# A change to a kernel

A Trainium2 kernel in Tile for eight cores. Each change is traced through the code before it is run; then its result is given, and at the end why.

## The inputs

From the reference program:

~~~python
kernel_name = 'mk_seq_postln_d1_jaxref_r4_cd425a'
~~~

The reference program's inputs, by name, type and shape, before any split over the cores:

~~~text
L0_attn_x: bfloat16 [8, 512, 256]
L0_attn_ln_w: bfloat16 [2, 256]
L0_attn_ln_b: bfloat16 [2, 256]
L0_attn_in_proj_w: bfloat16 [2, 1160, 256]
L0_attn_conv_w: bfloat16 [2, 640, 4]
L0_attn_conv_b: bfloat16 [2, 640]
L0_attn_dt_bias: bfloat16 [2, 8]
L0_attn_A_log: bfloat16 [2, 8]
L0_attn_D: bfloat16 [2, 8]
L0_attn_rms_w: bfloat16 [2, 512]
L0_attn_out_proj_w: bfloat16 [2, 256, 512]
L0_ffn_gate_w: bfloat16 [256, 8]
L0_ffn_gate_b: bfloat16 [8]
L0_ffn_w1: bfloat16 [8, 256, 2048]
L0_ffn_b1: bfloat16 [8, 2048]
L0_ffn_w2: bfloat16 [8, 1024, 256]
L0_ffn_b2: bfloat16 [8, 256]
~~~

## The kernel

This version passes the check below.

~~~python
import concourse.bass as bass
from concourse import mybir
from concourse import replica_groups as rg
F32 = mybir.dt.float32
F16 = mybir.dt.float16
BF16 = mybir.dt.bfloat16
ALU = mybir.AluOpType
ACT = mybir.ActivationFunctionType
EPS = 1e-5
CAP = 192
PRIO = 400
def input_shard_spec():
    return {"L0_attn_x": (("core_a", "core_b", "hbm"), None, None)}
def kernel(tc, ins, outs):
    nc = tc.nc
    V, S, G, T = nc.vector, nc.scalar, nc.gpsimd, nc.tensor
    out = outs[0]
    P = 128
    x_d = ins["L0_attn_x"]
    from contextlib import ExitStack
    with ExitStack() as es:
        cst = es.enter_context(tc.sbuf_pool(name="cst", bufs=1))
        sm = es.enter_context(tc.sbuf_pool(name="sm", bufs=2))
        aes = ExitStack()
        aw = aes.enter_context(tc.sbuf_pool(name="aw", bufs=1))
        wp = aes.enter_context(tc.sbuf_pool(name="wp", bufs=1))
        wk2 = aes.enter_context(tc.sbuf_pool(name="wk2", bufs=2))
        wk4 = aes.enter_context(tc.sbuf_pool(name="wk4", bufs=4))
        wk3 = aes.enter_context(tc.sbuf_pool(name="wk3", bufs=3))
        psM = aes.enter_context(tc.psum_pool(name="psM", bufs=2))
        psE = aes.enter_context(tc.psum_pool(name="psE", bufs=2))
        psS = aes.enter_context(tc.psum_pool(name="psS", bufs=1))
        xb = cst.tile([P, 4, 256], BF16, name="xb")
        nc.sync.dma_start(xb[:], x_d[0].rearrange("(c p) d -> p c d", p=P))
        wn, wdt, won = [], [], []
        rows = aw.tile([26, P], BF16, name="rows")
        cwr = aw.tile([10, 512], BF16, name="cwr")
        dtbr = aw.tile([1, 16], BF16, name="dtbr")
        AD = aw.tile([P, 2, 16], BF16, name="AD")
        def load_w(l):
            w_d = ins["L0_attn_in_proj_w"]
            wn.append(wp.tile([P, 9, 256], BF16, name=f"wn{l}"))
            wdt.append(wp.tile([8, 256], BF16, name=f"wdt{l}"))
            won.append(wp.tile([P, 2, 512], BF16, name=f"won{l}"))
            nc.sync.dma_start(wn[l][:, 4:9, :], w_d[l, 512:1152, :].rearrange("(j p) d -> p j d", p=P))
            nc.sync.dma_start(wdt[l][:], w_d[l, 1152:1160, :])
            nc.sync.dma_start(wn[l][:, 0:4, :], w_d[l, 0:512, :].rearrange("(j p) d -> p j d", p=P))
            nc.sync.dma_start(won[l][:], ins["L0_attn_out_proj_w"][l].rearrange("(j p) d -> p j d", p=P))
        nc.scalar.dma_start(rows[10:14, :], ins["L0_attn_ln_w"][:, :].rearrange("l (j p) -> (l j) p", p=P))
        nc.scalar.dma_start(rows[14:18, :], ins["L0_attn_ln_b"][:, :].rearrange("l (j p) -> (l j) p", p=P))
        nc.scalar.dma_start(rows[0:10, :], ins["L0_attn_conv_b"][:, :].rearrange("l (j p) -> (l j) p", p=P))
        nc.scalar.dma_start(rows[18:26, :], ins["L0_attn_rms_w"][:, :].rearrange("l (j p) -> (l j) p", p=P))
        nc.gpsimd.dma_start(cwr[:], ins["L0_attn_conv_w"][:, :, :].rearrange("l (j p) k -> (l j) (p k)", p=P))
        load_w(0)
        nc.gpsimd.dma_start(dtbr[:], ins["L0_attn_dt_bias"][:, :].rearrange("(o l) h -> o (l h)", o=1))
        nc.gpsimd.dma_start(AD[:, 0, :], ins["L0_attn_A_log"][:, :].flatten().partition_broadcast(P))
        nc.gpsimd.dma_start(AD[:, 1, :], ins["L0_attn_D"][:, :].flatten().partition_broadcast(P))
        load_w(1)
        gwb = cst.tile([P, 2, 8], BF16, name="gwb")
        nc.sync.dma_start(gwb[:], ins["L0_ffn_gate_w"][:, :].rearrange("(k p) e -> p k e", p=P))
        gbb = cst.tile([1, 8], BF16, name="gbb")
        nc.sync.dma_start(gbb[:], ins["L0_ffn_gate_b"][:].rearrange("(o e) -> o e", o=1))
        b1b = cst.tile([P, P], BF16, name="b1b")
        nc.sync.dma_start(b1b[:], ins["L0_ffn_b1"][:, :].rearrange("e (j p) -> (e j) p", p=P))
        b2b = cst.tile([8, 256], BF16, name="b2b")
        nc.sync.dma_start(b2b[:], ins["L0_ffn_b2"][:, :])
        w1s, w2s = [], []
        def load_expert(e, pool):
            w = pool.tile([P, 2, 2048], BF16, name=f"w1_{e}")
            nc.sync.dma_start(w[:], ins["L0_ffn_w1"][e].rearrange("(k p) f -> p k f", p=P))
            w1s.append(w)
            w = pool.tile([P, 8, 256], BF16, name=f"w2_{e}")
            nc.sync.dma_start(w[:], ins["L0_ffn_w2"][e].rearrange("(k p) f -> p k f", p=P))
            w2s.append(w)
        for e in range(6):
            load_expert(e, cst)
        nc.scalar.preload_act_table_set("natural_log_exp_and_others")
        wz = cst.tile([P, 256], F16, name="wz")
        V.memset(wz[:], 1.0)
        ones = cst.tile([P, P], F16, name="ones")
        V.memset(ones[:], 1.0)
        nhalf = cst.tile([P, 4], F32, name="nhalf")
        V.memset(nhalf[:], -0.5)
        epsT = cst.tile([P, 1], F32, name="epsT")
        V.memset(epsT[:], EPS)
        def sel(nm, op, pat, base, cm, dt=F16):
            t = cst.tile([P, P], dt, name=nm)
            G.affine_select(out=t[:], in_=ones[:], pattern=pat, compare_op=op, fill=0.0, base=base, channel_multiplier=cm)
            return t
        identb = sel("identb", ALU.is_equal, [[-1, P]], 0, 1, BF16)
        ident = sel("ident", ALU.is_equal, [[-1, P]], 0, 1)
        tri_inc = sel("tri_inc", ALU.is_ge, [[1, P]], 0, -1)
        tri_gt = sel("tri_gt", ALU.is_gt, [[-1, P]], 0, 1)
        tri_lt = sel("tri_lt", ALU.is_gt, [[1, P]], 0, -1)
        iotai = cst.tile([P, CAP], mybir.dt.int32, name="iotai")
        G.iota(iotai[:], pattern=[[1, CAP]], base=1, channel_multiplier=0)
        iota = cst.tile([P, CAP], F16, name="iota")
        G.tensor_copy(iota[:], iotai[:])
        gw = cst.tile([P, 2, 8], F16, name="gw")
        G.tensor_copy(gw[:], gwb[:])
        b1 = cst.tile([P, 8, 16], F32, name="b1")
        b2 = cst.tile([8, 256], F16, name="b2")
        G.tensor_copy(b2[:], b2b[:])
        vec = aw.tile([P, 26], F32, name="vec")
        cwf = aw.tile([P, 4, 10], F32, name="cwf")
        Aneg = aw.tile([P, 16], F32, name="Aneg")
        Dp = aw.tile([P, 2, 4], F32, name="Dp")
        BTs = []
        for i in range(2):
            t = aw.tile([P, 256], F16, name=f"BT{i}")
            V.memset(t[64:128, :], 0.0)
            BTs.append(t)
        pres = []
        for l in range(2):
            t = aw.tile([P, 5, 516], F16, name=f"pre{l}")
            V.memset(t[:, :, 0:4], 0.0)
            pres.append(t)
        WT = [aw.tile([P, 2, 1160], F16, name=f"WT{l}") for l in range(2)]
        WoT = [aw.tile([P, 4, 256], F16, name=f"WoT{l}") for l in range(2)]
        dconv = [aw.tile([P, 5, 4, P], F16, name=f"dconv{l}") for l in range(2)]
        dD = [aw.tile([P, 4, P], F16, name=f"dD{l}") for l in range(2)]
        def warm(ps, n, rhs=None):
            for _ in range(n):
                T.matmul(ps[:, 256:512], wz[:, 0:128], wz[:] if rhs is None else rhs, start=False, stop=True, skip_group_check=True)
        def prep_vec():
            ps = psM.tile([P, 26], BF16, name="mm", tag="mm")
            T.transpose(ps[:], rows[:], identb[0:26, 0:26])
            V.tensor_copy(vec[:], ps[:])
        def prep_cw():
            ps = psM.tile([P, 4, 10], BF16, name="mm", tag="mm")
            for k in range(4):
                T.transpose(ps[:, k, :], cwr[:].rearrange("r (p k) -> r k p", k=4)[:, k, :], identb[0:10, 0:10])
            V.tensor_copy(cwf[:], ps[:])
        def prep_b1():
            ps = psM.tile([P, P], BF16, name="mm", tag="mm")
            T.transpose(ps[:], b1b[:], identb[:])
            V.tensor_copy(b1[:].rearrange("p e j -> p (e j)"), ps[:])
        def prep_AD():
            S.activation(Aneg[:], AD[:, 0, :], ACT.Exp)
            G.tensor_scalar(Aneg[:], Aneg[:], -1.0, None, ALU.mult)
            for l in range(2):
                for hh in range(2):
                    G.tensor_copy(Dp[64 * hh:64 * hh + 64, l, :], AD[64 * hh:64 * hh + 64, 1, :].rearrange("p (l q two) -> p l q two", l=2, two=2)[:, l, :, hh])
        def prep_xbc(l):
            for k in range(2):
                ps = psM.tile([P, 5, P], BF16, name="mm", tag="mm")
                for j in range(5):
                    T.transpose(ps[:, j, :], wn[l][:, 4 + j, k * P:(k + 1) * P], identb[:])
                S.copy(WT[l][:, k, 512:1152], ps[:].rearrange("p a b -> p (a b)"))
            ps = psM.tile([P, 2, 8], BF16, name="mm", tag="mm")
            for k in range(2):
                T.transpose(ps[:, k, :], wdt[l][:, k * P:(k + 1) * P], identb[0:8, 0:8])
            S.copy(WT[l][:, :, 1152:1160], ps[:])
        def prep_z(l):
            for k in range(2):
                ps = psM.tile([P, 4, P], BF16, name="mm", tag="mm")
                for j in range(4):
                    T.transpose(ps[:, j, :], wn[l][:, j, k * P:(k + 1) * P], identb[:])
                S.copy(WT[l][:, k, 0:512], ps[:].rearrange("p a b -> p (a b)"))
        def prep_o(l):
            ps = psM.tile([P, 4, 256], BF16, name="mm", tag="mm")
            for j in range(4):
                for m in range(2):
                    T.transpose(ps[:, j, m * P:(m + 1) * P], won[l][:, m, j * P:(j + 1) * P], identb[:])
            for j in range(4):
                V.tensor_scalar(WoT[l][:, j, :], ps[:, j, :], vec[:, 18 + 4 * l + j:19 + 4 * l + j], None, ALU.mult)
        def prep_dconv(l, eng):
            for j in (4, 0, 1, 2, 3):
                for k in range(4):
                    eng.tensor_scalar(dconv[l][:, j, k, :], ident[:], cwf[:, k, 5 * l + j:5 * l + j + 1], None, ALU.mult)
        def prep_dD(l, eng):
            for j in range(4):
                eng.tensor_scalar(dD[l][:, j, :], ident[:], Dp[:, l, j:j + 1], None, ALU.mult)
        x1T = cst.tile([P, 2, 512], F16, name="x1T")
        hn = [cst.tile([P, 4, 256], F32, name=f"hn{l}") for l in range(2)]
        hx = cst.tile([P, 4, 256], F32, name="hx")
        hs = [xb, hn[0]]
        res = [xb, hx]
        x1h = cst.tile([P, 4, 256], F16, name="x1h")
        Ps0 = cst.tile([P, 4, 2 * CAP], F16, name="Ps0")
        xg0 = cst.tile([P, 2, 2 * CAP], F16, name="xg0")
        gmv = cst.tile([P, 4, 2], F32, name="gmv")
        grs = cst.tile([P, 4], F32, name="grs")
        lg = cst.tile([P, 4, 8], F32, name="lg")
        m8 = cst.tile([P, 4, 8], F32, name="m8")
        mk = cst.tile([P, 4, 8], F16, name="mk")
        posm = cst.tile([P, 4, 8], F32, name="posm")
        posB = cst.tile([P, 4, 8], F32, name="posB")
        st = {}
        def ln2(src, c0, dst, tag, pool):
            bs = sm.tile([P, 2, 6], F32, name="bs" + tag)
            mv = sm.tile([P, 2, 2], F32, name="mv" + tag)
            rs = sm.tile([P, 2], F32, name="rs" + tag)
            for c in range(2):
                V.bn_stats(bs[:, c, :], src[:, c0 + c, :])
                V.bn_aggr(mv[:, c, :], bs[:, c, :])
            if pool:
                V.tensor_scalar(rs[:], mv[:, :, 1], EPS, None, ALU.add)
                G.tensor_tensor(rs[:], rs[:], nhalf[:, 0:2], ALU.pow)
            else:
                S.activation(rs[:], mv[:, :, 1], ACT.Ln, bias=epsT[:])
                S.activation(rs[:], rs[:], ACT.Exp, scale=-0.5)
            for c in range(2):
                V.tensor_scalar(dst(c), src[:, c0 + c, :], mv[:, c, 0:1], rs[:, c:c + 1], ALU.subtract, ALU.mult)
        def A_steps(l, g):
            D = st[(l, g)] = {}
            hps, hpt = (psE, "pe") if (l, g) == (1, 1) else (psM, "mm")
            c0 = 2 * g
            def a0():
                u = D["u"] = wk2.tile([P, 2, 256], F16, name="u")
                ln2(hs[l], c0, lambda c: u[:, c, :], "a", (l, g) == (1, 1))
            def a1():
                uT = D["uT"] = wk2.tile([P, 2, 256], F16, name="uT")
                pst = hps.tile([P, 4, 2, P], F16, name=hpt, tag=hpt)
                ps = pst[:, 0:2]
                if l + g == 1:
                    for k in range(6):
                        T.transpose(pst[:, 3, 1, :], ident[:], ident[:])
                for k in range(2):
                    for c in range(2):
                        T.transpose(ps[:, k, c, :], D["u"][:, c, k * P:(k + 1) * P], ident[:])
                for k in range(2):
                    w, b = vec[:, 10 + 2 * l + k:11 + 2 * l + k], vec[:, 14 + 2 * l + k:15 + 2 * l + k]
                    if (k == 0 and (l, g) != (1, 0)) or (l, g) == (1, 1):
                        V.tensor_scalar(uT[:, k, :], ps[:, k].rearrange("p c t -> p (c t)"), w, b, ALU.mult, ALU.add)
                    else:
                        S.activation(uT[:, k, :], ps[:, k].rearrange("p c t -> p (c t)"), ACT.Identity, bias=b, scale=w)
            def a2():
                pst = psS.tile([P, 512], F32, name="sm", tag="sm")
                ps = pst[:, 0:16].rearrange("p (c h) -> p c h", c=2)
                for c in range(2):
                    T.matmul(ps[:, c, :], ones[0:1, :], dtbr[:, 8 * l:8 * l + 8], start=(c == 0), stop=False, skip_group_check=True)
                    for k in range(2):
                        T.matmul(ps[:, c, :], D["uT"][:, k, c * P:(c + 1) * P], WT[l][:, k, 1152:1160], start=False, stop=(k == 1), skip_group_check=True)
                D["pdt"] = ps
            def a2s():
                ps = D["pdt"]
                ab = sm.tile([P, 2, 8], F32, name="ab")
                S.activation(ab[:], ps, ACT.Abs)
                S.activation(ab[:], ab[:], ACT.Exp, scale=-1.0)
                S.activation(ab[:], ab[:], ACT.Ln, bias=1.0)
                dt = D["dt"] = wk2.tile([P, 2, 8], F32, name="dt")
                V.scalar_tensor_tensor(dt[:], ps, 0.0, ab[:], ALU.max, ALU.add)
                dA = sm.tile([P, 2, 8], F32, name="dA")
                V.tensor_tensor(dA[:], dt[:], Aneg[:, 8 * l:8 * l + 8].unsqueeze(1).broadcast_to([P, 2, 8]), ALU.mult)
                dAh = D["dAh"] = wk2.tile([P, 2, 8], F16, name="dAh")
                V.tensor_scalar(dAh[:], dA[:], -30000.0, None, ALU.max)
                Wt = D["Wt"] = [wk3.tile([P, 8, P], F16, name="Wt") for _ in range(2)]
                for c in range(2):
                    for eng, o in ((V, slice(0, 4)), (V if (l, g, c) == (1, 1, 0) else G, slice(4, 8))):
                        eng.tensor_tensor(Wt[c][:, o], tri_inc[:].unsqueeze(1).broadcast_to([P, 4, P]),
                                          dAh[:, c, o].unsqueeze(2).broadcast_to([P, 4, P]), ALU.mult)
            def a3(js):
                def f():
                    ps = hps.tile([P, 2, 256], F32, name=hpt, tag=hpt)
                    n = len(js)
                    for i, j in enumerate(js):
                        for k in range(2):
                            T.matmul(ps[:, i, :], WT[l][:, k, 512 + j * P:512 + (j + 1) * P], D["uT"][:, k, :], start=(i == 0 and k == 0), stop=(k == 1), skip_group_check=True)
                    (S.copy if js[0] == 0 or l == 1 else V.tensor_copy)(pres[l][:, js[0]:js[0] + n, 4 + 256 * g:260 + 256 * g], ps[:, 0:n, :])
                return f
            def a4():
                ps = psS.tile([P, 2, 8], F32, name="sm", tag="sm")
                T.matmul(ps[:].rearrange("p c h -> p (c h)"), tri_gt[:], D["dAh"][:].rearrange("p c h -> p (c h)"), start=True, stop=True)
                de = D["de"] = wk2.tile([P, 2, 8], F16, name="de")
                S.activation(de[:], ps[:], ACT.Exp)
                D["L"] = [wk4.tile([P, 8, P], F16, name="L") for _ in range(2)]
                D["E"] = wk2.tile([P, 2, 4, P], F16, name="E")
                D["El"] = wk2.tile([P, 2, 4, 1], F32, name="El")
            def a5(c, q):
                def f():
                    ps = psE.tile([P, 4, P], F32, name="pe", tag="pe")
                    T.matmul(ps[:], tri_gt[:], D["Wt"][c][:, 4 * q:4 * q + 4, :], start=True, stop=True)
                    S.activation(D["L"][c][:, 4 * q:4 * q + 4, :], ps[:], ACT.Exp)
                return f
            def a5e(c):
                def f():
                    ps = psE.tile([P, 4, P], F32, name="pe", tag="pe")
                    for hh in range(2):
                        T.matmul(ps[64 * hh:64 * hh + 64], ones[:, 0:64], D["Wt"][c][:].rearrange("p (q two) t -> p q two t", two=2)[:, :, hh, :], start=True, stop=True, skip_group_check=True)
                    S.activation(D["E"][:, c], ps[:], ACT.Exp)
                    S.activation(D["El"][:, c], ps[:, :, P - 1:P], ACT.Exp)
                return f
            def a6(js):
                def f():
                    if js[0] == 4:
                        D["xT"] = wk2.tile([P, 4, 256], F16, name="xT")
                        D["CC"] = wk2.tile([P, 256], F16, name="CC")
                        D["BT"] = BTs[g]
                    ps = psE.tile([P, 2, 256], F32, name="pe", tag="pe") if js[0] == 2 and (l == 0 or g == 1) else psM.tile([P, 2, 256], F32, name="mm", tag="mm")
                    for i, j in enumerate(js):
                        for k in range(4):
                            T.matmul(ps[:, i, :], dconv[l][:, j, k, :], pres[l][:, j, 256 * g + 1 + k:256 * g + 257 + k], start=(i == 0 and k == 0), stop=(k == 3), skip_group_check=True)
                    for i, j in enumerate(js):
                        cb = vec[:, 5 * l + j:5 * l + j + 1]
                        if j < 4:
                            S.activation(D["xT"][:, j, :], ps[:, i, :], ACT.Silu, bias=cb)
                        else:
                            S.activation(D["BT"][0:64, :], ps[0:64, i, :], ACT.Silu, bias=cb[0:64])
                            S.activation(D["CC"][64:128, :], ps[64:128, i, :], ACT.Silu, bias=cb[64:128])
                            (G if (l, g) == (1, 0) else V).tensor_copy(D["CC"][0:64, :], D["CC"][64:128, :])
                return f
            def a7(jp):
                def f():
                    if jp == 0:
                        D["zs"] = wk2.tile([P, 4, 256], F16, name="zs")
                    ps = psM.tile([P, 2, 256], F32, name="mm", tag="mm")
                    for i in range(2):
                        j = 2 * jp + i
                        for k in range(2):
                            T.matmul(ps[:, i, :], WT[l][:, k, j * P:(j + 1) * P], D["uT"][:, k, :], start=(i == 0 and k == 0), stop=(k == 1), skip_group_check=True)
                    S.activation(D["zs"][:, 2 * jp:2 * jp + 2, :], ps[:], ACT.Silu)
                return f
            def hp(f):
                def g():
                    with tc.high_priority(offset=PRIO):
                        f()
                return g
            H = dict(ln=hp(a0), uT=hp(a1), dt=hp(a2), sp=hp(a2s), p4=a3((4,)), p01=a3((0, 1)), p23=a3((2, 3)), de=a4)
            C = dict(L=[a5(0, 0), a5(0, 1), a5(1, 0), a5(1, 1)], E=[a5e(0), a5e(1)], bc=a6((4,)), x=[a6((0, 1)), a6((2, 3))], z=[a7(0), a7(1)])
            return H, C
        def B_pre(l, g):
            D = st[(l, g)]
            def p0():
                px = psS.tile([P, 2, 4, P], F16, name="px", tag="px")
                for cc in range(2):
                    for j in range(4):
                        T.transpose(px[:, cc, j, :], D["xT"][:, j, cc * P:cc * P + P], ident[:])
                pb = psS.tile([P, 2, P], F16, name="pbt", tag="py" if (l, g) == (1, 0) else "sm")
                for cc in range(2):
                    T.transpose(pb[:, cc, :], D["BT"][:, cc * P:cc * P + P], ident[:])
                xdt = D["xdt"] = wk2.tile([P, 2, 8, 64], F16, name="xdt")
                Bt = D["Bt"] = wk2.tile([P, 2, 64], F16, name="Bt")
                (V.tensor_copy if (l, g) == (1, 0) else S.copy)(Bt[:], pb[:, :, 0:64])
                D["xdd"] = []
                for cc in range(2):
                    V.tensor_tensor(xdt[:, cc], px[:, cc].rearrange("p a (b q) -> p (a b) q", q=64),
                                    D["dt"][:, cc, :].unsqueeze(2).broadcast_to([P, 8, 64]), ALU.mult)
                    if 2 * g + cc < 3:
                        xdd = wk2.tile([P, 8, 64], F16, name="xdd")
                        G.tensor_tensor(xdd[:], xdt[:, cc], D["de"][:, cc, :].unsqueeze(2).broadcast_to([P, 8, 64]), ALU.mult)
                        D["xdd"].append(xdd)
            def p1():
                pg = psE.tile([P, 2, P], F32, name="pe", tag="pe") if (l, g) == (1, 1) else psS.tile([P, 2, P], F32, name="pg", tag="pb")
                for cc in range(2):
                    T.matmul(pg[:, cc, :], D["BT"][:, cc * P:cc * P + P], D["CC"][:, cc * P:cc * P + P], start=(cc == 0), stop=True, skip_group_check=True)
                Gm = wk2.tile([P, 2, P], F16, name="Gm")
                V.tensor_tensor(Gm[:], pg[:], tri_inc[:].unsqueeze(1).broadcast_to([P, 2, P]), ALU.mult)
                D["M"] = []
                for cc in range(2):
                    M = wk2.tile([P, 8, P], F16, name="M")
                    V.tensor_tensor(M[:], D["L"][cc][:], Gm[:, cc, :].unsqueeze(1).broadcast_to([P, 8, P]), ALU.mult)
                    D["M"].append(M)
                    if 2 * g + cc > 0:
                        (V if (l, g) == (1, 1) else G).tensor_tensor(D["E"][:, cc], D["E"][:, cc], D["CC"][:, cc * P:cc * P + P].unsqueeze(1).broadcast_to([P, 4, P]), ALU.mult)
            return [p0, p1]
        def B_steps(l, g, cc):
            D = st[(l, g)]
            c = 2 * g + cc
            cs = slice(cc * P, cc * P + P)
            R = {}
            def b2():
                py = R["py"] = (psE.tile([P, 4, P], F32, name="pe", tag="pe") if (g, cc) == (1, 1) else psS.tile([P, 4, P], F32, name="py", tag="py"))
                for q in range(4):
                    T.matmul(py[:, q, :], dD[l][:, q, :], D["xT"][:, q, cs], start=(q == 0), stop=False, skip_group_check=True)
                if c > 0:
                    S0 = st[(l, "S")]
                    for h in range(8):
                        o = slice((h % 2) * 64, (h % 2) * 64 + 64)
                        T.matmul(py[o, h // 2, :], S0[o, h // 2, :], D["E"][o, cc, h // 2, :], start=False, stop=False, skip_group_check=True)
            def b3():
                py = R["py"]
                for h in range(8):
                    o = (h % 2) * 64
                    T.matmul(py[o:o + 64, h // 2, :], D["xdt"][:, cc, h, :], D["M"][cc][:, h, :], start=False, stop=True, skip_group_check=True)
                if cc == 0:
                    D["yz"] = wk2.tile([P, 4, 256], F16, name="yz")
                def state():
                    if c < 3:
                        pS = psS.tile([P, 4, 64], F32, name="pb", tag="pb")
                        for hh in range(2):
                            T.matmul(pS[64 * hh:64 * hh + 64], D["Bt"][:, cc, :], D["xdd"][cc][:].rearrange("p (q two) x -> p q two x", two=2)[:, :, hh, :], start=True, stop=True, skip_group_check=True)
                        Sn = wk2.tile([P, 4, 64], F16, name="Sn")
                        if c == 0:
                            V.tensor_copy(Sn[:], pS[:])
                        else:
                            tmp = wk2.tile([P, 4, 64], F32, name="tmp")
                            (G if (l, g) == (1, 1) else V).tensor_tensor(tmp[:], st[(l, "S")][:], D["El"][:, cc].broadcast_to([P, 4, 64]), ALU.mult)
                            V.tensor_tensor(Sn[:], pS[:], tmp[:], ALU.add)
                        st[(l, "S")] = Sn
                def prod():
                    V.tensor_tensor(D["yz"][:, :, cs], py[:], D["zs"][:, :, cs], ALU.mult)
                    sq = R["sq"] = wk2.tile([P, 4, P], BF16, name="sq")
                    if (l, g) == (1, 1):
                        S.activation(sq[:], D["yz"][:, :, cs], ACT.Square)
                    else:
                        V.tensor_tensor(sq[:], D["yz"][:, :, cs], D["yz"][:, :, cs], ALU.mult)
                for f in ((prod, state) if (l, g) == (1, 1) else (state, prod)):
                    f()
            def b4():
                pqt = psS.tile([P, 512], F32, name="sm", tag="sm")
                pq = pqt[:, 0:1]
                if (l, g) == (1, 1):
                    warm(pqt, 2)
                for j in range(4):
                    T.matmul(pq, R["sq"][:, j, :], ones[:, 0:1], start=(j == 0), stop=(j == 3), skip_group_check=True)
                rr = sm.tile([P, 1], F32, name="rr")
                V.tensor_scalar(rr[:], pq, 1.0 / 512.0, EPS, ALU.mult, ALU.add)
                G.tensor_tensor(rr[:], rr[:], nhalf[:, 0:1], ALU.pow)
                R["rr"] = rr
            def b5():
                rr = R["rr"]
                po = psS.tile([P, 256], F32, name="pb", tag="pb")
                for j in range(4):
                    T.matmul(po[:], D["yz"][:, j, cs], WoT[l][:, j, :], start=(j == 0), stop=(j == 3))
                V.scalar_tensor_tensor(hn[l][:, c, :], po[:], rr[:], res[l][:, c, :], ALU.mult, ALU.add)
                if l == 0:
                    G.tensor_tensor(hx[:, c, :], hn[0][:, c, :], xb[:, c, :], ALU.add)
            def b45():
                b4()
                b5()
            return [b2, b3, b45, b4, b5]
        def G_steps(c):
            ya = hn[1][:, c, :]
            def ga():
                bs = sm.tile([P, 6], F32, name="gbs")
                V.bn_stats(bs[:], ya)
                V.bn_aggr(gmv[:, c, :], bs[:])
                S.activation(grs[:, c:c + 1], gmv[:, c, 1:2], ACT.Ln, bias=epsT[:])
                S.activation(grs[:, c:c + 1], grs[:, c:c + 1], ACT.Exp, scale=-0.5)
            def gb():
                V.tensor_scalar(x1h[:, c, :], ya, gmv[:, c, 0:1], grs[:, c:c + 1], ALU.subtract, ALU.mult)
            def g1():
                ps = psE.tile([P, 8, P], F16, name="pe", tag="pe")
                for k in range(3 if c < 2 else 8):
                    T.transpose(ps[:, 7, :], ident[:], ident[:])
                for k in range(2):
                    T.transpose(ps[:, k, :], x1h[:, c, k * P:(k + 1) * P], ident[:])
                S.copy(x1T[:, :, c * P:(c + 1) * P], ps[:, 0:2, :])
                pgt = psM.tile([P, 512], F32, name="mm", tag="mm")
                pg = pgt[:, 0:8]
                T.matmul(pg, ones[0:1, :], gbb[:], start=True, stop=False, skip_group_check=True)
                warm(pgt, 2 if c < 2 else 3)
                for k in range(2):
                    T.matmul(pg, x1T[:, k, c * P:(c + 1) * P], gw[:, k, :], start=False, stop=(k == 1), skip_group_check=True)
                st[("pg", c)] = pg
            def g2():
                pg = st[("pg", c)]
                V.max(m8[:, c, :], pg)
                V.tensor_scalar(mk[:, c, :], pg, m8[:, c, 1:2], None, ALU.is_ge)
                if c < 2:
                    V.tensor_copy(lg[:, c, :], pg)
            def g3():
                ppt = psS.tile([P, 512], F32, name="px", tag="px")
                pp = ppt[:, 0:8]
                if c < 2:
                    warm(ppt, 2)
                for i in range(c):
                    T.matmul(pp, ones[:], mk[:, i, :], start=(i == 0), stop=False, skip_group_check=True)
                T.matmul(pp, tri_lt[:], mk[:, c, :], start=(c == 0), stop=True, skip_group_check=True)
                V.scalar_tensor_tensor(posm[:, c, :], pp, 1.0, mk[:, c, :], ALU.add, ALU.mult)
            def g4():
                if c < 2:
                    g3()
                for i in range(2):
                    V.tensor_scalar(Ps0[:, c, i * CAP:(i + 1) * CAP], iota[:], posm[:, c, i:i + 1], None, ALU.is_equal)
                if c == 0:
                    st["gat"] = [psS.tile([P, 512], F32, name="py", tag="py"), psS.tile([P, 512], F32, name="pb", tag="pb")]
                for k in range(2):
                    T.matmul(st["gat"][k][:, 0:2 * CAP], x1h[:, c, k * P:(k + 1) * P], Ps0[:, c, :], start=(c == 0), stop=(c == 3), skip_group_check=True)
                if c == 3:
                    fin = psE.tile([P, 512], F32, name="pe", tag="pe")
                    for n, rhs in ((8, mk[:, 3, :].unsqueeze(1).broadcast_to([P, 16, 8])), (5, Ps0[:, 3, 0:P])):
                        for _ in range(n):
                            T.matmul(fin[:, 0:P], wz[:, 0:P], rhs, start=True, stop=True, skip_group_check=True)
                if c == 3:
                    silu_set()
                    V.tensor_copy(xg0[:, 0, :], st["gat"][0][:, 0:2 * CAP])
                    S.copy(xg0[:, 1, :], st["gat"][1][:, 0:2 * CAP])
                if c > 1:
                    V.tensor_copy(lg[:, c, :], st[("pg", c)])
                if c == 3:
                    V.tensor_copy(posB[:], posm[:])
            return dict(a=ga, b=gb, t=g1, m=g2, s=g3, p=g4)
        def merge(a, b):
            i = 0
            for n, f in enumerate(a):
                f()
                while i < len(b) and (i + 1) * len(a) <= (n + 1) * len(b):
                    b[i]()
                    i += 1
            for f in b[i:]:
                f()
        def exp_set():
            nc.scalar.preload_act_table_set("natural_log_exp_and_others")
        def silu_set():
            nc.scalar.preload_act_table_set("silu_and_others")
        def run(*fs):
            for f in fs:
                f()
        order = tc.manual_schedule(engines={mybir.EngineType.Activation})
        with order:
            (H0, C0), (H1, C1) = A_steps(0, 0), A_steps(0, 1)
            wps = psS.tile([P, 512], F32, name="py", tag="py")
            T.matmul(wps[:], ones[:], wz[:, 0:1].broadcast_to([P, 512]), start=True, stop=True, skip_group_check=True)
            warm(wps, 18)
            H0["ln"]()
            warm(wps, 6, st[(0, 0)]["u"][:, 0, :])
            prep_vec()
            prep_cw()
            H1["ln"]()
            H0["uT"]()
            warm(wps, 6, st[(0, 0)]["uT"][:, 0, :])
            prep_AD()
            prep_xbc(0)
            run(H0["dt"], H0["sp"], H0["p4"], H0["p01"], H0["p23"], H0["de"])
            prep_dconv(0, V)
            prep_dD(0, V)
            run(H1["uT"], *C0["L"][:2], H1["dt"], H1["sp"], *C0["L"][2:], *C0["E"], H1["p4"], H1["p01"], H1["p23"], H1["de"])
            prep_z(0)
            prep_o(0)
            run(*C1["L"], *C1["E"], silu_set, C0["bc"], *C0["x"], *C0["z"])
            Bp, B0, B1 = B_pre(0, 0), B_steps(0, 0, 0), B_steps(0, 0, 1)
            run(Bp[1], Bp[0], C1["bc"], B0[0], C1["x"][0], B0[1], C1["x"][1], B0[2], *C1["z"], exp_set)
            prep_xbc(1)
            run(*B1[:3])
            prep_dconv(1, V)
            prep_dD(1, V)
            (H2, C2), (H3, C3) = A_steps(1, 0), A_steps(1, 1)
            Bp, B0, B1 = B_pre(0, 1), B_steps(0, 1, 0), B_steps(0, 1, 1)
            run(H2["ln"], Bp[0], Bp[1], H2["uT"], B0[0], H2["dt"], H2["sp"], B0[1], H2["p4"], H2["p01"], H2["p23"], H2["de"], B0[2], *B1[:3])
            prep_z(1)
            prep_o(1)
            run(*C2["L"], *C2["E"], silu_set)
            Bp, B0, B1 = B_pre(1, 0), B_steps(1, 0, 0), B_steps(1, 0, 1)
            with tc.manual_schedule(engines={mybir.EngineType.PE, mybir.EngineType.DVE}):
                run(H3["ln"], C2["bc"], C2["x"][0], H3["uT"], C2["x"][1], C2["z"][0], H3["dt"], Bp[1], C2["z"][1])
                run(Bp[0], exp_set, H3["sp"], B0[0], H3["p4"], H3["p01"], H3["p23"], H3["de"], B0[1])
            run(*C3["L"], *C3["E"], silu_set, C3["bc"], B0[2], *B1[:2], *C3["x"])
            prep_b1()
            Bp3, B2, B3 = B_pre(1, 1), B_steps(1, 1, 0), B_steps(1, 1, 1)
            Gs = [G_steps(c) for c in range(4)]
            run(Bp3[0], B1[2], *C3["z"], exp_set)
            run(Bp3[1], Gs[0]["a"])
            G0, G1, G2, G3 = Gs
            with tc.manual_schedule(engines={mybir.EngineType.DVE}):
                run(B2[0], B2[1], G1["a"], G0["b"], B3[0], G1["b"], G0["t"], B3[1], G0["m"], B2[3], G1["t"], B2[4], B3[3], G2["a"], G1["m"], B3[4],
                    G3["a"], G2["b"], G0["p"], G3["b"], G2["t"], G3["t"], G1["p"], G2["m"], G3["m"], G2["s"], G2["p"], G3["s"], G3["p"])
        aes.close()
        wk = es.enter_context(tc.sbuf_pool(name="moe", bufs=1))
        wk2 = es.enter_context(tc.sbuf_pool(name="moe2", bufs=2))
        wk3 = es.enter_context(tc.sbuf_pool(name="moe3", bufs=4))
        psH = es.enter_context(tc.psum_pool(name="psH", bufs=4))
        psG = es.enter_context(tc.psum_pool(name="psG", bufs=2))
        psO = es.enter_context(tc.psum_pool(name="psO", bufs=1))
        for e in (6, 7):
            load_expert(e, wk)
        Ps = [Ps0] + [wk.tile([P, 4, 2 * CAP], F16, name=f"Ps{p}") for p in range(1, 4)]
        Pw = [wk.tile([P, 4, 2 * CAP], F16, name=f"Pw{p}") for p in range(4)]
        def slots(p):
            for c in range(4):
                for i in range(2):
                    e = 2 * p + i
                    V.tensor_scalar(Ps[p][:, c, i * CAP:(i + 1) * CAP], iota[:], posB[:, c, e:e + 1], None, ALU.is_equal)
        def wslots(p):
            for c in range(4):
                for i in range(2):
                    e = 2 * p + i
                    G.tensor_scalar(Pw[p][:, c, i * CAP:(i + 1) * CAP], iota[:], posB[:, c, e:e + 1], Wg[:, c, e:e + 1], ALU.is_equal, ALU.mult)
        acct = [psO.tile([P, 2, 256], F32, name=f"acc{g}") for g in range(2)]
        acc = [acct[c // 2][:, c % 2, :] for c in range(4)]
        xgs, pts, ats, yws = {}, {}, {}, {}
        def gather(p):
            xg = wk2.tile([P, 2, 2 * CAP], F16, name="xg")
            for k in range(2):
                ps = psG.tile([P, 2 * CAP], F32, name="gt", tag="gt")
                for c in range(4):
                    T.matmul(ps[:], x1h[:, c, k * P:(k + 1) * P], Ps[p][:, c, :], start=(c == 0), stop=(c == 3))
                (V.tensor_copy if k == 0 else S.copy)(xg[:, k, :], ps[:])
            xgs[p] = xg
        def ptrans(p):
            pt = wk2.tile([P, 3, 4, P], F16, name="pt")
            for hf in range(2):
                ps = psG.tile([P, 6, P], F16, name="gt", tag="gt")
                for i in range(6):
                    b, c = divmod(hf * 6 + i, 4)
                    T.transpose(ps[:, i, :], Pw[p][:, c, b * P:(b + 1) * P], ident[:])
                (V.tensor_copy if hf == 0 else S.copy)(pt[:].rearrange("p b c t -> p (b c) t")[:, hf * 6:hf * 6 + 6, :], ps[:])
            pts[p] = pt
        def w1(p, i, fs):
            e = 2 * p + i
            if p not in ats:
                ats[p] = wk2.tile([P, 8, 2 * CAP], BF16, name="at")
            o = slice(i * CAP, (i + 1) * CAP)
            for f in fs:
                ps = psH.tile([P, 2, CAP], F32, name="h", tag="h")
                for g in range(2):
                    col = (1 - g) * 1024 + f * P
                    for k in range(2):
                        T.matmul(ps[:, g, :], w1s[e][:, k, col:col + P], xgs[p][:, k, o], start=(g == 0 and k == 0), stop=(k == 1), skip_group_check=True)
                sg = wk3.tile([P, CAP], BF16, name="sg")
                S.activation(sg[:], ps[:, 0, :], ACT.Silu, bias=b1[:, e, 8 + f:9 + f])
                V.scalar_tensor_tensor(ats[p][:, f, o], ps[:, 1, :], b1[:, e, f:f + 1], sg[:], ALU.add, ALU.mult)
        def w2(p, last=False):
            yw = wk2.tile([P, 3, 256], BF16, name="yw")
            at = ats[p]
            for b in range(3):
                ps = psH.tile([P, 256], F32, name="y", tag="h")
                if b == 1:
                    for i in range(2):
                        for f in range(8):
                            T.matmul(ps[64 * i:64 * i + 64, :], at[:, f, P + 64 * i:P + 64 * i + 64], w2s[2 * p + i][:, f, :],
                                     start=(f == 0), stop=(f == 7), skip_group_check=True)
                else:
                    for f in range(8):
                        T.matmul(ps[:], at[:, f, b * P:(b + 1) * P], w2s[2 * p + b // 2][:, f, :], start=(f == 0), stop=(f == 7))
                (V.tensor_copy if b == 1 else S.copy)(yw[:, b, :], ps[:])
            yws[p] = yw
        def scatter(p):
            order = [(b, c) for b in range(3) for c in range(4)]
            if p == 3:
                order = [(0, 0), (0, 1), (1, 0), (1, 1), (0, 2), (2, 0), (2, 1), (0, 3), (1, 2), (1, 3), (2, 2), (2, 3)]
            for b, c in order:
                T.matmul(acc[c], pts[p][:, b, c, :], yws[p][:, b, :], start=False, stop=(p == 3 and b == 2), skip_group_check=True)
        with tc.manual_schedule(engines={mybir.EngineType.PE, mybir.EngineType.Activation, mybir.EngineType.Pool}):
            xgs[0] = xg0
            for c in range(4):
                T.matmul(acc[c], ident[:], x1h[:, c, :], start=(c % 2 == 0), stop=False, skip_group_check=True)
            mid = sm.tile([P, 4, 1], F32, name="mid")
            V.tensor_tensor(mid[:], m8[:, :, 0:1], m8[:, :, 1:2], ALU.add)
            ex = sm.tile([P, 4, 8], F32, name="ex")
            V.scalar_tensor_tensor(ex[:], mid[:].broadcast_to([P, 4, 8]), -0.5, lg[:], ALU.mult, ALU.add)
            S.activation(ex[:], ex[:], ACT.Tanh)
            V.tensor_scalar(ex[:], ex[:], 0.5, 0.5, ALU.mult, ALU.add)
            Wg = sm.tile([P, 4, 8], F32, name="Wg")
            V.tensor_tensor(Wg[:], ex[:], mk[:], ALU.mult)
            Wgh = sm.tile([P, 4, 8], F16, name="Wgh")
            V.tensor_copy(Wgh[:], Wg[:])
            ppt = psG.tile([P, 512], F32, name="pp", tag="gt")
            pp = ppt[:, 0:8]
            for c in range(4):
                T.matmul(pp, ones[:], mk[:, c, :], start=(c == 0), stop=(c == 3), skip_group_check=True)
            mxf = sm.tile([P, 1], F32, name="mxf")
            V.tensor_reduce(mxf[:], pp, mybir.AxisListType.X, ALU.max)
            mxi = sm.tile([P, 1], mybir.dt.int32, name="mxi")
            V.tensor_copy(mxi[:], mxf[:])
            wslots(0)
            slots(1)
            pwt = psG.tile([8, 4, P], F16, name="pwt", tag="gt")
            w1(0, 0, range(0, 2))
            for c in range(4):
                T.transpose(pwt[:, c, :], Wgh[:, c, :], ident[:])
            WgT = sm.tile([8, 4, P], F16, name="WgT")
            S.copy(WgT[:], pwt[:])
            w1(0, 0, range(2, 4))
            for c in range(4):
                T.matmul(acc[c], WgT[:, c, :], b2[:], start=False, stop=False, skip_group_check=True)
            for p in range(4):
                w1(p, 0, range(4, 8))
                if p == 0:
                    over = nc.values_load(mxi[0:1, 0:1], min_val=0, max_val=512)
                w1(p, 1, range(0, 4))
                if p < 3:
                    gather(p + 1)
                w1(p, 1, range(4, 8))
                ptrans(p)
                if p < 3:
                    if p < 2:
                        slots(p + 2)
                    wslots(p + 1)
                if p == 3:
                    nc.scalar.preload_act_table_set("natural_log_exp_and_others")
                w2(p)
                if p < 3:
                    w1(p + 1, 0, range(0, 4))
                scatter(p)
            with tc.If(over > CAP):
                Wov = wk.tile([P, 4, 8], F32, name="Wov")
                V.tensor_scalar(Wov[:], posm[:], float(CAP), None, ALU.is_gt)
                V.tensor_tensor(Wov[:], Wov[:], Wg[:], ALU.mult)
                for e in range(8):
                    for c in range(4):
                        at = wk.tile([P, 8, P], BF16, name="ato")
                        for f in range(8):
                            ps = psH.tile([P, 2, P], F32, name="h", tag="h")
                            for g in range(2):
                                col = (1 - g) * 1024 + f * P
                                for k in range(2):
                                    T.matmul(ps[:, g, :], w1s[e][:, k, col:col + P], x1T[:, k, c * P:(c + 1) * P], start=(g == 0 and k == 0), stop=(k == 1), skip_group_check=True)
                            sg = wk3.tile([P, P], BF16, name="sg")
                            S.activation(sg[:], ps[:, 0, :], ACT.Silu, bias=b1[:, e, 8 + f:9 + f])
                            V.scalar_tensor_tensor(at[:, f, :], ps[:, 1, :], b1[:, e, f:f + 1], sg[:], ALU.add, ALU.mult)
                        ps = psH.tile([P, 256], F32, name="y", tag="h")
                        for f in range(8):
                            T.matmul(ps[:], at[:, f, :], w2s[e][:, f, :], start=(f == 0), stop=(f == 7))
                        yo = wk.tile([P, 256], F32, name="yo")
                        V.tensor_scalar(yo[:], ps[:], Wov[:, c, e:e + 1], None, ALU.mult)
                        V.tensor_tensor(acc[c], acc[c], yo[:], ALU.add)
                nc.scalar.preload_act_table_set("natural_log_exp_and_others")
        obs = [wk.tile([P, 256], BF16, name=f"ob{c}") for c in range(4)]
        every = [wk.tile([P, 8, 256], BF16, name=f"every{c}") for c in range(4)]
        bs, mv, rs = ([wk.tile([P, n], F32, name=f"o{t}{c}") for c in range(4)] for n, t in ((6, "bs"), (2, "mv"), (1, "rs")))
        with tc.manual_schedule(engines={mybir.EngineType.DVE, mybir.EngineType.Activation}):
            for g in range(2):
                for c in (2 * g, 2 * g + 1):
                    V.bn_stats(bs[c][:], acc[c])
                    V.bn_aggr(mv[c][:], bs[c][:])
                    S.activation(rs[c][:], mv[c][:, 1:2], ACT.Ln, bias=epsT[:])
                    S.activation(rs[c][:], rs[c][:], ACT.Exp, scale=-0.5)
                for c in (2 * g, 2 * g + 1):
                    V.tensor_scalar(obs[c][:], acc[c], mv[c][:, 0:1], rs[c][:], ALU.subtract, ALU.mult)
        o_d = out[:, :, :].rearrange("r (c p) d -> p r c d", p=P)
        with tc.collective(replica_groups=[list(range(8))], shared_outs=[t[:] for t in every], sems=4) as cc:
            for arm in tc.SwitchCoreId([mybir.EngineType.Pool, mybir.EngineType.SP, mybir.EngineType.Activation], n=128):
                rank = arm.logical % 8
                base = arm.logical - rank
                root = rg.PhysicalAddress.from_phys(rg.logical_to_physical_core_id(base))
                for c in range(4):
                    cc.remote_dma(every[c][:, rank, :], obs[c][:], remote_sem=cc.sems[c],
                                  pid=root.pnc, routing_id=root.rid, dma_engine_mask=rg.get_dma_mask_from_physical(arm.pa.phys, root.phys))
                if rank == 0:
                    total = sum(rg.get_dma_mask_from_physical(rg.logical_to_physical_core_id(base + r), root.phys).bit_count() for r in range(8))
                    for c in range(4):
                        cc.wait_inc(cc.sems[c], total, acquire=[every[c][:]])
                        (nc.sync if c % 2 == 0 else nc.scalar).dma_start(out=o_d[:, :, c, :], in_=every[c][:])
~~~

## The check

Each version is built for the chip and then run in the instruction-level simulator with its race detector on. The run must end, and the outputs must be finite and agree with the reference within bounds. A version can fail by a data race, a semaphore race, a deadlock, NaN or inf, wrong values, a read of memory that it has not written, or a refusal by the build. The simulator fills memory that was never written with NaN and refuses most reads of bytes that still belong to an earlier tile. Tile gives a tile its slot at its first write; tiles of one tag take their slots in the order in which the code first writes them, while other ready work may be reordered; a deadlock over slots is found when the kernel is built.

## Change 1, to the kernel above

~~~diff
--- before.py
+++ after.py
@@ -213,7 +213,7 @@
                 uT = D["uT"] = wk2.tile([P, 2, 256], F16, name="uT")
                 pst = hps.tile([P, 4, 2, P], F16, name=hpt, tag=hpt)
                 ps = pst[:, 0:2]
-                if l + g == 1:
+                if (l, g) == (0, 1):
                     for k in range(6):
                         T.transpose(pst[:, 3, 1, :], ident[:], ident[:])
                 for k in range(2):
@@ -326,7 +326,7 @@
                 for cc in range(2):
                     for j in range(4):
                         T.transpose(px[:, cc, j, :], D["xT"][:, j, cc * P:cc * P + P], ident[:])
-                pb = psS.tile([P, 2, P], F16, name="pbt", tag="py" if (l, g) == (1, 0) else "sm")
+                pb = psM.tile([P, 2, P], F16, name="mm", tag="mm") if (l, g) == (0, 1) else psS.tile([P, 2, P], F16, name="pbt", tag="py" if (l, g) == (1, 0) else "sm")
                 for cc in range(2):
                     T.transpose(pb[:, cc, :], D["BT"][:, cc * P:cc * P + P], ident[:])
                 xdt = D["xdt"] = wk2.tile([P, 2, 8, 64], F16, name="xdt")
@@ -341,7 +341,7 @@
                         G.tensor_tensor(xdd[:], xdt[:, cc], D["de"][:, cc, :].unsqueeze(2).broadcast_to([P, 8, 64]), ALU.mult)
                         D["xdd"].append(xdd)
             def p1():
-                pg = psE.tile([P, 2, P], F32, name="pe", tag="pe") if (l, g) == (1, 1) else psS.tile([P, 2, P], F32, name="pg", tag="pb")
+                pg = psE.tile([P, 2, P], F32, name="pe", tag="pe") if g == 1 else psS.tile([P, 2, P], F32, name="pg", tag="pb")
                 for cc in range(2):
                     T.matmul(pg[:, cc, :], D["BT"][:, cc * P:cc * P + P], D["CC"][:, cc * P:cc * P + P], start=(cc == 0), stop=True, skip_group_check=True)
                 Gm = wk2.tile([P, 2, P], F16, name="Gm")
@@ -352,7 +352,7 @@
                     V.tensor_tensor(M[:], D["L"][cc][:], Gm[:, cc, :].unsqueeze(1).broadcast_to([P, 8, P]), ALU.mult)
                     D["M"].append(M)
                     if 2 * g + cc > 0:
-                        (V if (l, g) == (1, 1) else G).tensor_tensor(D["E"][:, cc], D["E"][:, cc], D["CC"][:, cc * P:cc * P + P].unsqueeze(1).broadcast_to([P, 4, P]), ALU.mult)
+                        (V if g == 1 else G).tensor_tensor(D["E"][:, cc], D["E"][:, cc], D["CC"][:, cc * P:cc * P + P].unsqueeze(1).broadcast_to([P, 4, P]), ALU.mult)
             return [p0, p1]
         def B_steps(l, g, cc):
             D = st[(l, g)]
@@ -405,8 +405,12 @@
                 for j in range(4):
                     T.matmul(pq, R["sq"][:, j, :], ones[:, 0:1], start=(j == 0), stop=(j == 3), skip_group_check=True)
                 rr = sm.tile([P, 1], F32, name="rr")
-                V.tensor_scalar(rr[:], pq, 1.0 / 512.0, EPS, ALU.mult, ALU.add)
-                G.tensor_tensor(rr[:], rr[:], nhalf[:, 0:1], ALU.pow)
+                if c > 0:
+                    S.activation(rr[:], pq, ACT.Ln, scale=1.0 / 512.0, bias=epsT[:])
+                    S.activation(rr[:], rr[:], ACT.Exp, scale=-0.5)
+                else:
+                    V.tensor_scalar(rr[:], pq, 1.0 / 512.0, EPS, ALU.mult, ALU.add)
+                    G.tensor_tensor(rr[:], rr[:], nhalf[:, 0:1], ALU.pow)
                 R["rr"] = rr
             def b5():
                 rr = R["rr"]
@@ -522,16 +526,20 @@
             run(*C1["L"], *C1["E"], silu_set, C0["bc"], *C0["x"], *C0["z"])
             Bp, B0, B1 = B_pre(0, 0), B_steps(0, 0, 0), B_steps(0, 0, 1)
             run(Bp[1], Bp[0], C1["bc"], B0[0], C1["x"][0], B0[1], C1["x"][1], B0[2], *C1["z"], exp_set)
+            run(*B1[:3])
             prep_xbc(1)
-            run(*B1[:3])
             prep_dconv(1, V)
             prep_dD(1, V)
             (H2, C2), (H3, C3) = A_steps(1, 0), A_steps(1, 1)
             Bp, B0, B1 = B_pre(0, 1), B_steps(0, 1, 0), B_steps(0, 1, 1)
-            run(H2["ln"], Bp[0], Bp[1], H2["uT"], B0[0], H2["dt"], H2["sp"], B0[1], H2["p4"], H2["p01"], H2["p23"], H2["de"], B0[2], *B1[:3])
+            run(Bp[1], Bp[0], H2["ln"], H2["uT"], B0[0], H2["dt"], H2["sp"], B0[1], H2["p4"], H2["p01"], H2["p23"], H2["de"], B0[2], *B1[:2])
+            fil = psM.tile([P, 512], F32, name="mm", tag="mm")
+            for t in (st[(0, 1)]["xdt"][:, 1, 0:4, :], st[(0, 1)]["M"][0][:, 0:2, :]):
+                for _ in range(4):
+                    T.matmul(fil[:, 0:256], wz[:, 0:P], t, start=True, stop=True, skip_group_check=True)
             prep_z(1)
             prep_o(1)
-            run(*C2["L"], *C2["E"], silu_set)
+            run(*C2["L"][:3], B1[2], C2["L"][3], *C2["E"], silu_set)
             Bp, B0, B1 = B_pre(1, 0), B_steps(1, 0, 0), B_steps(1, 0, 1)
             with tc.manual_schedule(engines={mybir.EngineType.PE, mybir.EngineType.DVE}):
                 run(H3["ln"], C2["bc"], C2["x"][0], H3["uT"], C2["x"][1], C2["z"][0], H3["dt"], Bp[1], C2["z"][1])
~~~

### Trace

1. The hunks in order:
   - a1: the six filler transposes into `pst[:, 3, 1, :]` now run for (0,1) only, no longer for (1,0).
   - p0: for (0,1), `pb` moves from psS tag "sm" to psM tag "mm".
   - p1: for (0,1), `pg` moves from psS "pb" to psE "pe".
   - p1: the `E` times `CC` product for (0,1) moves from Pool to DVE.
   - b4: for c > 0, `rr` comes from ScalarE Ln and Exp instead of DVE plus Pool `pow`.
   - Schedule: `B1[:3]` of (0,0) now precedes `prep_xbc(1)`. Bp of (0,1) runs p1, p0 ahead of `H2["ln"]`. A tile `fil` in "mm" takes eight matmuls. The last step of B1 for (0,1) moves between C2's third and fourth L steps.

2. Filler removal. Does anything read `pst[:, 3, 1, :]`? a1 reads only `ps = pst[:, 0:2]`, written in full by the transposes over k and c. Those bytes were pure filler, so (1,0) loses nothing.

3. `pb` in "mm". The tile is [128, 2, 128] F16, 512 bytes per partition, within one bank. psM has 2 slots. For (0,1) the first write is the cc=0 transpose. Both halves are written, then `S.copy(Bt[:], pb[:, :, 0:64])` is the only read, in the same function. The next "mm" tiles in code order are H2's `pst`, then the a3 tiles. Could a later "mm" tile need this slot before the copy has its turn on ScalarE? The copy stands in code before H2's Ln, and ScalarE follows code order, so the release depends only on earlier code. The transposes read `BTs[1]`, filled in `C1["bc"]` (rows 0:64) and by the opening memset (rows 64:128). Closed.

4. `pg` in "pe". Shape [128, 2, 128] F32 is 1 KiB. psE has 2 slots. The write is two matmuls, with start only at cc=0. The second meets cleared bits on disjoint columns and overwrites, which agrees with the Trainium skill's PSUM page. Gm reads it at once on DVE. Earlier "pe" users in code are C1's L and E tiles, `a6((2,3))` of (0,1), and the py of `B1[0]` for (0,0) only if (g, cc) is (1,1), which is false there. All end before this point. The next is py of `B1[0]` for (0,1), consumed by prod in `B1[1]`. No tile stays open across more than one later allocation.

5. p1 before p0, both before `H2["ln"]`. p1 uses `D["L"]`, `D["BT"]`, `D["CC"]` and `D["E"]`, all from C1's L, E and bc steps, run earlier. p0 uses `xT`, complete after `C1["x"]`, `dt` from `H1["sp"]`, and `de`. The M ring has 2 slots: (0,1) writes the third and fourth tiles, needing M of (0,0) cc=0 and cc=1 finished. Their readers are b3 in B0 and in `B1[:3]` of (0,0), both earlier. xdd: the third tile needs the first, read by state at c=0. Closed.

6. E product on DVE. Operands are F16 SBUF tiles starting at partition 0, [128, 4, 128] with a broadcast on the second. DVE takes them. cc=0 and cc=1 are both multiplied before b2 reads `D["E"]` for c = 2 and 3. `El` is a separate tile, so the in-place product does not disturb it.

7. b4 on ScalarE. `pq` is [128,1] F32 PSUM; func(scale·in + bias) gives Ln(sum/512 + EPS), then Exp(-0.5·), the same rsqrt as the pow. The sum of squares is nonnegative and EPS positive, so no NaN. `epsT` is set at the start. ScalarE reads PSUM legally. `pq` is complete at j=3 with start at j=0; for (1,1) the `warm` matmuls precede that in columns 256:512 only. rr stays a two-slot tile read in b5.

8. Which activation table is active at each new Ln? c=1 of layer 0: after `exp_set`. c=2 and 3 of layer 0: before the `silu_set` that follows `C2["E"]`. c=1 of layer 1: `B1[2]` in `run(Bp3[0], B1[2], *C3["z"], exp_set)`, after `silu_set`. Does that Ln run on the wrong table? The Trainium skill's ScalarE page says a missing function would give wrong values, but that a compiler pass puts a load before every activation that needs one. The If body's Silu after a natural-log preload relies on the same pass. The cost is extra loads, not an error. c=2 and 3 of layer 1 precede the `silu_set` in G3's p step.

9. Deadlock through ScalarE's fixed order. The new Ln of a c > 0 step sits behind earlier ScalarE work and needs sq, from DVE or ScalarE earlier in code. In the final DVE-ordered block: prod of B2, its sq, then `B2[3]`, `G1["t"]`, `B2[4]` reading rr. Every edge points forward in code. "sm": `B2[3]` pqt is last read by the Ln, and `B3[3]` pqt follows. No cycle.

10. Swap of `prep_xbc(1)` and `B1[:3]`. `WT[1]` columns 512:1160 are first read in `H2["dt"]`, later than both. `hn[0]` rows 0 and 1, read by `H2["ln"]`, come from b5 of c=0 and c=1, both earlier. Closed.

11. `fil`. Output `fil[:, 0:256]` F32, 1 KiB, one bank. Operand `xdt[:, 1, 0:4, :]` is 4·64 = 256 columns; `M[0][:, 0:2, :]` is 2·128 = 256. Both were written in Bp of (0,1); their slots are not refilled until Bp of (1,0), since xdt's third and M's fifth tile come there. Every matmul has start=True, and nobody reads `fil`. The eight writes are all on TensorE. The tile frees its slot afterwards for `prep_z(1)`.

12. The delayed last step of B1 for (0,1), c=3. It uses sq, yz, WoT[0], `res[0]`, "sm" and "pb". Between `B1[1]` and it come `prep_z(1)`, `prep_o(1)` and three C2 L steps, using "mm" and "pe" only. sq's next writer is (1,0) c=0, after it. yz's third tile needs only (0,0) freed. `H3["ln"]` reads `hn[0]` rows 2 and 3, and the b5 writing row 3 stands earlier in code. hx row 3 is written by Pool there and read in layer 1 at c=3. C2's L steps read Wt and dAh of (1,0), untouched. Closed.

13. Weighing. All moved PSUM tiles close before their slot's next user in code order, every new operand is written earlier, and the arithmetic is unchanged. The riskiest access is the layer-1 c=1 Ln after `silu_set`, closed by the automatic table load. The forecast is that the version passes.

Verdict before the run: it passes the check (chance of passing: 89 in 100).

### Result

The version passed the check.

## Why change 1 passed

A near version read memory that it had not written, or went out of bounds:

~~~text
concourse.bass_interp.WorkerFailure: Worker process crashed during simulation: 1 (exit code 1), 2 (exit code 1), 3 (exit code 1), 4 (exit code 1), 5 (exit code 1), 6 (exit code 1), 7 (exit code 1), 8 (exit code 1)
Worker 1 raised RuntimeError: Attempt to read data for psum tensor mm_962 (id: 72) accessed memory that's potentially conflicting with
- mm_903 (line 255, id: 66)
(The other workers' errors are in this exception's `raised`, and on stderr.)
~~~

From that version to this one:

~~~diff
--- before.py
+++ after.py
@@ -536,5 +536,6 @@
             fil = psM.tile([P, 512], F32, name="mm", tag="mm")
             for t in (st[(0, 1)]["xdt"][:, 1, 0:4, :], st[(0, 1)]["M"][0][:, 0:2, :]):
-                warm(fil, 4, t)
+                for _ in range(4):
+                    T.matmul(fil[:, 0:256], wz[:, 0:P], t, start=True, stop=True, skip_group_check=True)
             prep_z(1)
             prep_o(1)
~~~

The easiest place to break was the new filler tile `fil`, in tag "mm" of psM, whose two slots already carry other tiles' sums. The line that keeps it right is `T.matmul(fil[:, 0:256], wz[:, 0:P], t, start=True, stop=True, skip_group_check=True)`.

The Trainium skill's PSUM page gives the rule. A matmul with the first-matmul flag clears the bank's written bits on the 32-partition quadrants it writes, and overwrites; without it, the matmul adds wherever an earlier matmul left the bit set, so it reads the old bytes.

The near version called `warm(fil, 4, t)`, and `warm` issues `start=False` on `ps[:, 256:512]`. Nothing had written `fil` first. The message says that reading `mm_962` touched memory conflicting with `mm_903`, and names the line of a3's `ps = hps.tile([P, 2, 256], F32, name=hpt, tag=hpt)`. That tile is likely one of H2's p01 or p23, whose second half occupies columns 256:512 with its bits set.

The other `warm` calls differ. `wps` and `pgt` get a `start=True` matmul first. In b4 and g3, `warm` does come first, but the bank's earlier users left those columns' bits clear: only low columns were matmul-written after a clear, or, under tag "px" before the first g3, only F16 transposes wrote, which clear the bank's bits and set none.

The remaining moves keep their writer before their reader.

On a chip. No chip run of this version is shown, and a pass in the simulator leaves that open.

The trace in hindsight. The forecast was right. Step 11 decided it with "Every matmul has start=True", but it did not say why that flag matters, and step 13 ranked the layer-1 Ln, not `fil`, as riskiest.

False details:
- Step 11: "not refilled until Bp of (1,0), since xdt's third" tile comes there. By the two-slot count of step 5, the third xdt replaces (0,0)'s; the slot `fil` reads goes to the fourth, in Bp of (1,1). For M the claim holds.
- Step 12: "C2's L steps read Wt and dAh". a5 reads `D["Wt"]` and `tri_gt`; a4 reads `dAh`.
- Step 12: "sq's next writer is (1,0) c=0". That is the fifth sq and replaces c=2's; c=3's slot goes to c=1.
- Step 4: the list of earlier "pe" users leaves out `a6((2,3))` of (0,0), run in `C0["x"]` after C1's E steps. By the two-slot count `pg` follows that tile; its Silu reads stand earlier in code, so the conclusion holds.
- Step 12: the list between `B1[1]` and the delayed step leaves out `fil`, which also uses "mm".
- Step 13: "the arithmetic is unchanged" holds for the formula only; for c > 0, `rr` now comes from ScalarE's Ln and Exp tables instead of `pow`, so its rounding may differ.

The pass settles step 9's ordering doubt for the check only; the extra loads' cost was not measured.

To carry over. When a filler matmul is put into a newly allocated PSUM tile that nothing has written yet, check that its first matmul has `start=True`, or that the bank's previous users left the written bits clear on those columns; unread output does not excuse an accumulating write.
